# A change to a kernel

A Trainium2 kernel in raw Bass. Each change is traced through the code before it is run; then its result is given, and at the end why.

## The inputs

The reference program's inputs, by name, type and shape:

~~~text
x: float32 [16, 128, 256]
ctx_2048: float32 [16, 128, 256]
mask_BxS2_ff1: float32 [16, 128]
L0_attn_Wq: float32 [256, 256]
L0_attn_bq: float32 [256]
L0_attn_Bq: float32 [16, 256]
L0_attn_Aq: float32 [256, 16]
L0_attn_Wk: float32 [256, 256]
L0_attn_bk: float32 [256]
L0_attn_Bk: float32 [16, 256]
L0_attn_Ak: float32 [256, 16]
L0_attn_Wv: float32 [256, 256]
L0_attn_bv: float32 [256]
L0_attn_Bv: float32 [16, 256]
L0_attn_Av: float32 [256, 16]
L0_attn_Wo: float32 [256, 256]
L0_attn_bo: float32 [256]
L0_attn_Bo: float32 [16, 256]
L0_attn_Ao: float32 [256, 16]
L0_xattn_ssm_kernel: float32 [16, 256]
L0_xattn_D: float32 [16]
L0_ffn_W: float32 [256, 256]
L0_ffn_gate_w: float32 [8, 256]
L0_ffn_A: float32 [8, 16, 256]
L0_ffn_B: float32 [8, 256, 16]
L1_attn_W_K: float32 [16, 128, 256]
L1_attn_W_Q: float32 [16, 128, 256]
L1_attn_W_V: float32 [16, 128, 256]
L1_attn_W_O: float32 [256, 2048]
L1_xattn_Wq: float32 [256, 256]
L1_xattn_bq: float32 [256]
L1_xattn_Wk: float32 [256, 256]
L1_xattn_bk: float32 [256]
L1_xattn_Wv: float32 [256, 256]
L1_xattn_bv: float32 [256]
L1_xattn_Wqf: float32 [64, 16]
L1_xattn_Wkf: float32 [64, 16]
L1_xattn_Wo: float32 [256, 256]
L1_xattn_bo: float32 [256]
L1_ffn_sim_matrix: float32 [256, 32]
L1_ffn_gates: float32 [32]
L1_ffn_w_q: float32 [32, 64, 256]
L1_ffn_w_k: float32 [32, 64, 256]
L1_ffn_w_v: float32 [32, 64, 256]
L1_ffn_o_weights: float32 [32, 64, 256]
~~~

## The kernel

This version passes the check below. Parts that the changes do not touch are left out, as marked.

~~~python
from contextlib import ExitStack
from dataclasses import dataclass
import concourse.bass as bass
from concourse import mybir
F32 = mybir.dt.float32
F32R = mybir.dt.float32r
ALU = mybir.AluOpType
ACT = mybir.ActivationFunctionType
AX = mybir.AxisListType.X
P = 128
NB = 16
G = 4
NG = NB // G
D = 256
DC = D // P
# ... lines 16 to 21 left out
        self.eng, self.sem, self.it, self.per, self.n = eng, sem, it, per, 0
# ... lines 23 to 45 left out
class Norm:
    def __init__(self, pr, ctx):
        nc = pr.nc
        self.nc, self.pr = nc, pr
        sb = lambda n, shape, dt: ctx.enter_context(nc.sbuf_tensor(f"norm_{n}", shape, dt))
        self.stats = sb("stats", [P, G, 6], F32)
# ... lines 52 to 59 left out
        self.s_xn = sem("xn_ready")
        self.s_tr = sem("xT_in_psum")
        self.s_hi = sem("xT_hi_ready")
        self.s_lo = sem("xT_ready")
    def enter_stage(self, stage, split_stages, banks):
        self.base, self.split_base, self.banks = stage * NG, split_stages * NG, banks
    def done(self, it):
        return it + (self.base + 1)
    def split(self, it):
        return it + (self.split_base + 1)
# ... lines 70 to 80 stand in the diff
        for j in range(G):
            last = nc.vector.bn_aggr(self.meanvar[:, j, :], self.stats[:, j, :])
# ... lines 83 to 96 stand in the diff
            .then_inc(self.s_pool, 1)
    def turn_chunk(self, pe, it, c, bank):
        for j in range(G):
            last = self.nc.tensor.transpose(bank[:, j * P:(j + 1) * P], self.xn[:, j, c * P:(c + 1) * P],
                                            self.pr.ident[:])
        last.then_inc(self.s_tr, 1)
    def hi_chunk(self, act, it, c, bank, hi):
        act.wait_ge(self.s_tr, DC * (self.done(it) - 1) + c + 1)
        self.nc.scalar.copy(hi[:, c, :], bank[:, :]).then_inc(self.s_hi, 1)
    def lo_chunk(self, dve, it, c, bank, hi, lo):
        dve.wait_ge(self.s_hi, DC * (self.done(it) - 1) + c + 1)
        self.nc.vector.tensor_tensor(lo[:, c, :], bank[:, :], hi[:, c, :].bitcast(F32), ALU.subtract)\
            .then_inc(self.s_lo, 1)
    def tensor_transpose(self, pe, it):
        pe.wait_ge(self.s_xn, self.done(it))
        for c in range(DC):
            self.turn_chunk(pe, it, c, self.banks[c])
    def scalar_hi(self, act, it, out=None):
        for c in range(DC):
            self.hi_chunk(act, it, c, self.banks[c], self.xT[0] if out is None else out)
# ... lines 117 to 119 left out
def stage_lora_attention(pr):
    nc, io, x, banks = pr.nc, pr.io, pr.x, pr.banks
    H, HD, R = 16, 16, 16
    RG = 4
    U = G * RG
    N = NG * U
    LORA = 0.5
    b_p, b_s, b_t, b_v = banks[0:2], banks[2:6], banks[6], banks[7]
    with ExitStack() as ctx:
        sb = lambda n, shape, dt=F32: ctx.enter_context(nc.sbuf_tensor(f"la_{n}", shape, dt))
        sem = lambda n: pr.sem(f"la_{n}")
        norm = pr.norm
# ... lines 132 to 143 left out
        VW = 2 * HD
        at = 2 * GH * NPAIR
        v = pr.shared[:, at:at + 2 * G * H * VW].rearrange("p (i j h c) -> p i j h c", i=2, j=G, h=H)
# ... lines 147 to 150 left out
        at += 2 * G * H * VW
        prob, probT = [pr.shared[:, at + 4 * P * n:at + 4 * P * (n + m)].rearrange("p (i s k) -> p i s k", i=m, s=4)
                       for n, m in ((0, NP), (NP, 2))]
        oT = (sb("oT_hi", [P, 2, DC, P], F32R), sb("oT_lo", [P, 2, DC, P], F32R))
# ... lines 155 to 159 left out
        q_ps, q_ok = sem("q_in_psum"), sem("q_ready")
        k_ps, k_ok = sem("k_in_psum"), sem("k_ready")
        v_ps, v_ok = sem("v_in_psum"), sem("v_ready")
        s_ps, max_ok, exp_ok = sem("scores_in_psum"), sem("negmax_ready"), sem("exps_ready")
        r_ok, prob_ok = sem("rsum_ready"), sem("probs_ready")
        t_ps, t_ok = sem("probsT_in_psum"), sem("probsT_ready")
        av_ps, ot_hi, ot_lo = sem("oT_in_psum"), sem("oT_hi_ready"), sem("oT_ready")
        o_ps, x_ok = sem("out_in_psum"), sem("x_updated")
        v_zero = sem("v_cleared")
# ... lines 169 to 179 stand in the diff
            if count > 0:
                eng.wait_ge(event, count)
        def load_x(eng, t):
            eng.dma_start(x[:, t * G:(t + 1) * G, :],
                          io["x"][t * G:(t + 1) * G].rearrange("b t d -> t b d")).then_inc(pr.x_loaded[t], 16)
# ... lines 185 to 199 left out
        def _(pool):
# ... lines 201 to 203 left out
            def add_bias(t, j):
                pool.wait_ge(norm.s_xn, norm.done(t))
# ... lines 206 to 213 left out
            FIRST = N - U - len(PIECES)
# ... lines 215 to 219 left out
            norm.pool_rstd(pool, 1)
            pool.wait_ge(bias_ok, 1)
            for j in range(G):
                add_bias(0, j)
            normalise(0)
# ... lines 225 to 231 stand in the diff
                if FIRST <= n < FIRST + len(PIECES):
# ... lines 233 to 239 stand in the diff
            def q_or_k(t, m, n, bank, done, parts=range(DC)):
                for c in parts:
                    last = product(nc, bank[:, :], pair(w, slice(None), n, c, slice(m * P, m * P + P)),
                                   pair(xT[t % 2], slice(None), c), c == 0, c == DC - 1)
                if c == DC - 1:
                    last.then_inc(done, 1)
# ... lines 246 to 254 left out
            def turn_x(t, c, bank):
                pe.wait_ge(norm.s_xn, norm.done(t))
                norm.turn_chunk(pe, t, c, bank)
            def scores(n):
                t = n // U
                if n % U == 0:
                    pe.wait_ge(q_ok, DC * (t + 1))
                    pe.wait_ge(k_ok, DC * (t + 1))
                for d in range(2):
                    wait(pe, exp_ok, n + d - RG + 1)
                for s in range(4):
                    m, e = divmod(s, 2)
                    for d in range(2):
                        j, r = divmod((n + d) % U, RG)
# ... lines 269 to 274 left out
            def turn(n):
                pe.wait_ge(prob_ok, n + 1)
                wait(pe, t_ok, n)
                for s in range(4):
                    last = nc.tensor.transpose(b_t[:, s * P:(s + 1) * P], prob[:, n % NP, s, :], pr.ident[:])
                last.then_inc(t_ps, 1)
            def weigh(n):
                t = n // U
                j, r = divmod(n % U, RG)
# ... lines 284 to 292 stand in the diff
            def project(b):
                g, j = divmod(b, G)
                pe.wait_ge(ot_lo, b + 1)
                wait(pe, x_ok, b)
                if j == 0 and g + 1 < NG:
                    pe.wait_ge(q_ok, DC * (g + 1) + 2)
                if j == 2 and g + 1 < NG:
                    pe.wait_ge(v_ok, 2 * (g + 1) + 1)
                for c in range(DC):
                    ins = product(nc, b_p[1][:, 0:D], pair(oT, slice(None), b % 2, c), pair(w, slice(None), 3, c),
                                  c == 0, c == DC - 1)
                ins.then_inc(o_ps, 1)
            def extra(g, u):
                t = g + 1
                if t == NG:
                    return
                if u == 0:
                    if g == 0:
                        pe.wait_ge(norm.s_lo, DC * norm.split(0) + 1)
                    else:
                        pe.wait_ge(v_ok, 2 * g + 2)
                    turn_x(t, 1, b_p[0])
                elif u == 1:
                    pe.wait_ge(norm.s_lo, DC * norm.split(t))
                    q_or_k(t, 0, 0, b_p[0], q_ps)
                elif u == 3:
                    pe.wait_ge(q_ok, DC * t + 1)
                    q_or_k(t, 0, 1, b_p[0], k_ps, (0,))
                elif u == 5:
                    pe.wait_ge(v_ok, 2 * t)
                    wait(pe, x_ok, G * g)
                    q_or_k(t, 1, 0, b_p[1], q_ps)
                elif u == 7:
                    q_or_k(t, 0, 1, b_p[0], k_ps, (1,))
                elif u == 9:
                    pe.wait_ge(k_ok, DC * t + 1)
                    q_or_k(t, 1, 1, b_p[0], k_ps)
                elif u == 10 and t + 1 < NG:
                    pe.wait_ge(k_ok, DC * t + 2)
                    turn_x(t + 1, 0, b_p[0])
                elif u == 11:
                    if t + 1 < NG:
                        pe.wait_ge(norm.s_lo, DC * norm.split(t) + 1)
                    else:
                        pe.wait_ge(k_ok, DC * t + 2)
                    values(t, 1, b_p[0], (0,))
                elif u == 13:
                    pe.wait_ge(x_ok, G * g + 2)
                    values(t, 0, b_p[1])
                elif u == 15:
                    values(t, 1, b_p[0], (1,))
# ... lines 344 to 357 left out
            pe.wait_ge(norm.s_lo, DC * norm.split(0))
            pe.wait_ge(w_lo, 2)
            for m in range(DC):
                q_or_k(0, m, 0, b_p[m], q_ps)
            pe.wait_ge(w_lo, 3)
            for m in range(DC):
                pe.wait_ge(q_ok, m + 1)
                q_or_k(0, m, 1, b_p[m], k_ps)
# ... lines 366 to 370 left out
            pe.wait_ge(v_ok, 1)
            turn_x(1, 0, b_p[0])
            pe.wait_ge(w_lo, 4)
            pe.wait_ge(bias_ok, 1)
            for n in range(N + ADD_AT):
                g, u = divmod(n, U)
                if n < N:
                    turn(n)
                    if n % 2 == 0 and n + RG < N:
                        scores(n + RG)
                if 1 <= n <= N:
                    weigh(n - 1)
                b = batch_due(n, PROJECT_AT)
                if b is not None:
                    project(b)
                if n < N:
                    extra(g, u)
        @block.scalar
        def _(act):
            act.dma_start(pr.ident[:], io["ident"]).then_inc(loaded, 16)
            act.dma_start(v_bias[:], io["l0_v_bias"]).then_inc(loaded, 16)
            act.dma_start(out_bias[:], io["l0_o_bias"]).then_inc(loaded, 16)
            act.dma_start(qk_bias[:], io["l0_qk_bias"]).then_inc(loaded, 16)
            act.dma_start(parity[:], io["parity"]).then_inc(loaded, 16)
            def keep_q(t, m, bank):
                act.wait_ge(q_ps, DC * t + m + 1)
                for e in range(2):
                    last = nc.scalar.activation(q[:, t % 2, e, m, :], bank[:, :], ACT.Identity,
                                                bias=q_bias[:, e, m:m + 1], scale=parity[:, e:e + 1])
                last.then_inc(q_ok, 1)
# ... lines 401 to 404 left out
            def keep_v(t, half, bank):
                act.wait_ge(v_ps, 2 * t + half + 1)
                wait(act, av_ps, U * (t - 1))
                src = bank[:, :].rearrange("p (j h e d) -> p j h e d", j=2, e=2, d=HD)
                own = v[:, t % 2, 2 * half:2 * half + 2].rearrange("p j (h e) c -> p j h e c", e=2)
                for e in range(2):
                    last = nc.scalar.copy(own[:, :, :, e, e * HD:(e + 1) * HD], src[:, :, :, e])
                last.then_inc(v_ok, 1)
            def exps(n):
                act.wait_ge(max_ok, n + 1)
                wait(act, t_ps, n - NP + 1)
                for s in range(4):
                    last = nc.scalar.activation(prob[:, n % NP, s, :], b_s[n % RG][:, s * P:(s + 1) * P], ACT.Exp,
                                                bias=negmax[:, n % NS, s:s + 1],
                                                accum_out=sums[:, n % NS, s:s + 1])
                last.then_inc(exp_ok, 1)
# ... lines 421 to 427 stand in the diff
                if u == 0 and 0 < g:
                    keep_v(g, 1, b_p[0])
                if t == NG:
                    return
                if u == 1:
                    norm.hi_chunk(act, t, 1, b_p[0], xT[t % 2][0])
                elif u == 2:
                    keep_q(t, 0, b_p[0])
                elif u == 6:
                    keep_q(t, 1, b_p[1])
                elif u == 8:
                    keep_k(t, 0, b_p[0])
                elif u == 10:
                    keep_k(t, 1, b_p[0])
                elif u == 11 and t + 1 < NG:
                    norm.hi_chunk(act, t + 1, 0, b_p[0], xT[(t + 1) % 2][0])
                elif u == 14:
                    keep_v(t, 0, b_p[1])
            for m, n in enumerate((0, 1, 2, 3)):
                act.wait_ge(w_f32, ORDER.index(n) + 1)
                nc.scalar.copy(w[0][:, n], w_raw[:, n]).then_inc(w_hi, 1)
# ... lines 449 to 452 left out
            for m in range(DC):
                keep_q(0, m, b_p[m])
# ... lines 455 to 462 left out
            for n in range(N + ADD_AT):
                g, u = divmod(n, U)
                b = batch_due(n, HI_AT)
                if b is not None:
                    keep_o(b)
                if n < N:
                    extra(g, u)
                if n + 2 < N:
                    exps(n + 2)
        @block.vector
        def _(dve):
            def row_max(n):
                dve.wait_ge(s_ps, n + 1)
                nc.vector.tensor_reduce(negmax[:, n % NS, :], b_s[n % RG][:, :].rearrange("p (s k) -> p s k", s=4),
# ... lines 477 to 480 left out
            def keep_probT(n):
                dve.wait_ge(t_ps, n + 1)
                wait(dve, av_ps, n - 1)
                nc.vector.tensor_copy(probT[:, n % 2, :, :], b_t[:, :].rearrange("p (s k) -> p s k", s=4))\
# ... lines 485 to 510 stand in the diff
            dve.wait_ge(pr.x_loaded[0], 16)
            norm.vector_norm(dve, 0)
            dve.wait_ge(loaded, 16 * NLOAD)
            for m, n in enumerate(ORDER):
                dve.wait_ge(w_ps, m + 1)
# ... lines 516 to 529 left out
            dve.wait_ge(pr.x_loaded[1], 16)
# ... lines 531 to 536 left out
            for n in range(N + ADD_AT + 1):
                g, u = divmod(n, U)
                if n + 1 < N:
                    inverse_sums(n + 1)
                if n + 3 < N:
# ... lines 542 to 547 left out
                if b is not None:
                    o_rest(b)
                if n < N:
                    keep_probT(n)
                b = batch_due(n, ADD_AT)
                if b is not None:
                    update(b)
                if n < N:
                    extra(g, u)
CONV_H, CONV_C = 16, 8
NPAIR = CONV_C * (CONV_C + 1) // 2
# ... lines 559 to 562 left out
def conv_products(pr, eng, i, distances=range(1, CONV_C)):
    own = conv_input(pr, i)
    for d in distances:
        last = eng.tensor_tensor(pr.kk[:, :, :, OFF[d]:OFF[d] + CONV_C - d], own[:, :, :, 0:CONV_C - d],
                                 own[:, :, :, d:CONV_C], ALU.mult)
# ... lines 568 to 575 left out
def stage_long_conv(pr):
# ... lines 577 to 581 left out
    N = G * NPAIR
# ... lines 583 to 586 left out
    with ExitStack() as ctx:
        sb = lambda n, shape, dt=F32: ctx.enter_context(nc.sbuf_tensor(f"lc_{n}", shape, dt))
        sem = lambda n: pr.sem(f"lc_{n}")
        norm = pr.norm
# ... lines 591 to 600 left out
        yq_ok, slot_ps, x_ok = sem("yq_ready"), sem("slot_turned"), sem("x_updated")
# ... lines 602 to 631 left out
        def _(pe):
            def conv(i):
# ... lines 634 to 637 left out
                for g, heads in enumerate(GROUPS):
# ... lines 639 to 641 left out
                    for n, h in enumerate(heads):
                        cols = slice(n * N, (n + 1) * N)
# ... lines 644 to 654 left out
            def sum_slots(i):
                if i == NG - 1:
                    pe.wait_ge(c_ok, NG * NGR)
                elif i > 0:
                    pe.wait_ge(x_ok, i * G)
                own = sum_banks(i)
                for s in range(C):
                    pe.wait_ge(yq_ok, i * C + s + 1)
                    for j in range(G):
                        for half in range(HALF):
                            first = (half * G + j) * H
                            last = nc.tensor.matmul(
                                own[j // 2][:, (j % 2) * D + half * P:(j % 2) * D + half * P + P],
                                yq[:, s, first:first + H, :], pr.ident[:], is_transpose=True,
# ... lines 669 to 680 left out
        def _(act):
# ... lines 682 to 685 left out
            def keep_conv(i):
# ... lines 687 to 689 left out
                for g, heads in enumerate(GROUPS):
                    act.wait_ge(c_ps, i * NGR + g + 1)
                    for half in range(HALF):
                        src = b_c[2 * (g % 2) + half][:, 0:len(heads) * N]
                        dst = buf[:, half].rearrange("p (b h) n -> p h b n", h=H)[:, heads[0]:heads[-1] + 1]
                        ins = nc.scalar.copy(dst, src.rearrange("p (h b n) -> p h b n", b=G, n=NPAIR))
# ... lines 696 to 700 left out
            nc.scalar.copy(pr.le_w[0], pr.le_w32[:]).then_inc(pr.le_hi, 1)
            nc.scalar.copy(pr.le_u[0][:], pr.le_u32[:]).then_inc(pr.le_hi, 1)
# ... lines 703 to 709 left out
            for j in range(G):
                nc.scalar.copy(sums[:, j, :], b_x[j // 2][:, (j % 2) * D:(j % 2) * D + D]).then_inc(sums_ok, 1)
            norm.scalar_hi(act, NG)
        @block.vector
        def _(dve):
            def add_sums(i):
                dve.wait_ge(slot_ps, (i + 1) * C)
                for j in range(G):
                    nc.vector.tensor_tensor(x[:, i * G + j, :], sum_banks(i)[j // 2][:, (j % 2) * D:(j % 2) * D + D],
                                            x[:, i * G + j, :], ALU.add).then_inc(x_ok, 1)
# ... lines 720 to 723 left out
            def apply(it):
                dve.wait_ge(norm.s_tr, DC * norm.done(it - 1))
                norm.vector_apply(dve, it)
# ... lines 727 to 742 left out
            norm.vector_stats(dve, 1)
            apply(1)
            for i in range(NG - 1):
# ... lines 746 to 748 left out
                if i + 2 < NG:
                    vector_pairs(i + 2)
                    norm.vector_stats(dve, i + 2)
# ... lines 752 to 756 left out
            dve.wait_ge(x_ok, G)
            norm.vector_stats(dve, NG)
# ... lines 759 to 761 left out
            dve.wait_ge(x_ok, 2 * G)
            norm.vector_stats(dve, NG + 1)
# ... lines 764 to 768 left out
def split_high(pr, n, b, raw):
    return pr.nc.scalar.copy(wide_part(pr.wide[n][0][:], n, b), raw)
# ... lines 771 to 773 left out
def stage_lora_experts(pr):
    nc, io, x, banks = pr.nc, pr.io, pr.x, pr.banks
    E, R, ALPHA, LOW = 8, 16, 16.0, -1e30
    W = D + E * R + E
    b_p, b_o, b_h = banks[0:2], banks[2:6], banks[6:8]
    w, up = pr.le_w, pr.le_u
    with ExitStack() as ctx:
        sb = lambda n, shape, dt=F32: ctx.enter_context(nc.sbuf_tensor(f"le_{n}", shape, dt))
        sem = lambda n: pr.sem(f"le_{n}")
        norm = pr.norm
# ... lines 784 to 807 left out
        o_ps, x_ok = sem("out_in_psum"), sem("x_updated")
# ... lines 809 to 850 left out
        def _(pe):
            def products(it, batches):
                pe.wait_ge(norm.s_lo, DC * norm.split(it))
                for j in batches:
# ... lines 855 to 861 left out
            def turn_input(it):
                pe.wait_ge(norm.s_lo, DC * norm.split(it - 1))
# ... lines 864 to 873 left out
            def expand(it):
                pe.wait_ge(h_lo, it + 1)
                for j in range(G):
                    if it == 3:
                        pe.wait_ge(out_kept, j + 1)
                    elif it > 0:
                        pe.wait_ge(x_ok, (it - 1) * G + j + 1)
                    product(nc, b_o[j][:, 0:D], pair(hT, slice(None), it % 2, slice(j * P, j * P + P)),
                            (up[0][:], up[1][:]), True, True).then_inc(o_ps, 1)
            first, rest = range(2), range(2, G)
            products(0, first)
            turn_input(1)
            products(0, rest)
            products(1, first)
            turn_input(2)
            products(1, rest)
            products(2, first)
# ... lines 891 to 907 left out
        def _(act):
            def keep_h(it, j):
                act.wait_ge(p_ps, it * G + j + 1)
                nc.scalar.copy(h[:, it * G + j, :], b_o[j][:, D:D + E * R])
                nc.scalar.copy(logit[:, it * G + j, :], b_o[j][:, D + E * R:W]).then_inc(h_ok, 1)
# ... lines 913 to 930 left out
            for it in range(NG):
# ... lines 932 to 934 left out
                nc.scalar.copy(hT[0][:, it % 2], b_h[it % 2][:, :]).then_inc(h_hi, 1)
            act.wait_ge(wide_lo, 2)
            for j in range(G):
                act.wait_ge(o_ps, 2 * G + j + 1)
                nc.scalar.copy(outs[:, j, :], b_o[j][:, 0:D]).then_inc(out_kept, 1)
            norm.scalar_hi(act, NG)
        @block.vector
        def _(dve):
            def add_main(it, batches):
                for j in batches:
# ... lines 945 to 947 left out
            def apply(it):
                dve.wait_ge(norm.s_tr, DC * norm.done(it - 1))
                norm.vector_apply(dve, it)
# ... lines 951 to 953 left out
            first, rest = range(2), range(2, G)
            apply(1)
            norm.vector_stats(dve, 2)
            add_main(0, first)
# ... lines 958 to 960 left out
            norm.vector_stats(dve, 3)
            add_main(1, first)
# ... lines 963 to 965 left out
            add_main(2, first)
# ... lines 967 to 996 left out
            def add(it):
                for j in range(G):
                    dve.wait_ge(o_ps, it * G + j + 1)
                    nc.vector.tensor_tensor(x[:, it * G + j, :], b_o[j][:, 0:D], x[:, it * G + j, :],
                                            ALU.add).then_inc(x_ok, 1)
# ... lines 1002 to 1007 left out
            dve.wait_ge(x_ok, G)
            norm.vector_stats(dve, NG)
# ... lines 1010 to 1012 left out
            norm.vector_apply(dve, NG)
# ... lines 1014 to 1020 left out
class WideDone:
# ... lines 1022 to 1025 left out
    x_ok: tuple
# ... lines 1027 to 1034 left out
def wide_attention(pr):
    nc, io, x, banks = pr.nc, pr.io, pr.x, pr.banks
    H, HD = 16, 128
    VH = 4
    SCALE = HD ** -0.5
    b_p, b_s, b_t, b_z, b_o = banks[0:2], banks[2:4], banks[4], banks[5], banks[6:8]
    with ExitStack() as ctx:
        sb = lambda n, shape, dt=F32: ctx.enter_context(nc.sbuf_tensor(f"wa_{n}", shape, dt))
        sem = lambda n: pr.sem(f"wa_{n}")
        norm = pr.norm
# ... lines 1045 to 1058 left out
        q_ps, q_ok, k_ps, k_ok = sem("q_in_psum"), sem("q_ready"), sem("k_in_psum"), sem("k_ready")
        v_ps, v_ok = sem("v_in_psum"), sem("v_ready")
# ... lines 1061 to 1065 left out
        o_ps, x_ok = sem("out_in_psum"), sem("x_updated")
# ... lines 1067 to 1112 left out
        def tensor_program(pe, after):
            norm.enter_stage(3, 2, b_p)
            def scores(n, s):
                pe.wait_ge(q_ok, BASE + n + 1)
# ... lines 1117 to 1122 left out
            def project_q(n, h, v_before):
                cols = slice(h * HD, (h + 1) * HD)
                pe.wait_ge(q_ok, BASE + n)
                pe.wait_ge(v_ok, BASE + v_before)
# ... lines 1127 to 1129 left out
                last.then_inc(q_ps, 1)
# ... lines 1131 to 1143 left out
            def values(n, unit, q_before):
                g, j = divmod(unit, G)
                pe.wait_ge(q_ok, BASE + q_before)
                pe.wait_ge(v_ok, BASE + n)
# ... lines 1148 to 1158 left out
            def weigh(it, h):
# ... lines 1160 to 1162 left out
                pe.wait_ge(v_ok, BASE + it * H + G * (g + 1))
# ... lines 1164 to 1168 left out
            def project(it, h):
# ... lines 1170 to 1172 left out
                if h == 0:
                    pe.wait_ge(x_ok, ONE + it * G)
# ... lines 1175 to 1179 left out
            def group(it, last):
                n_v = G
                for t in range(H):
# ... lines 1183 to 1194 left out
                    if turning:
                        pe.wait_ge(norm.s_lo, DC * norm.split(it + 1))
# ... lines 1197 to 1202 left out
                    if t == T_TURN:
                        pe.wait_ge(q_ok, BASE + it * H + H)
                        pe.wait_ge(v_ok, BASE + it * H + H)
# ... lines 1206 to 1208 left out
                    if last and t >= H - 2:
                        pe.wait_ge(norm.s_lo, DC * norm.split(NG))
# ... lines 1211 to 1221 left out
            pe.wait_ge(norm.s_lo, DC * norm.split(0))
# ... lines 1223 to 1234 left out
        def scalar_program(act, after):
# ... lines 1236 to 1243 left out
            def keep_q(n, s):
                act.wait_ge(q_ps, n + 1)
                act.wait_ge(s_ps, BASE + n - 1)
                nc.scalar.copy(q[:, s, :], b_p[0][:, :]).then_inc(q_ok, 1)
# ... lines 1248 to 1250 left out
            def keep_v(it, unit):
# ... lines 1252 to 1257 left out
                nc.scalar.copy(v[:, g % 2, j, :], b_p[0][:, :]).then_inc(v_ok, 1)
            def group(it, last):
                for t in range(H):
                    n = it * H + t
                    early, late = v_units(t, last)
                    if in_range(t + 2, last) and t < H - 2:
                        keep_q(n + 2, t % 2)
                    if in_range(t + 1, last):
                        exps(n + 1, (t + 1) % 2)
                    if t == H - 2 and not last:
                        keep_q(n + 2, t % 2)
# ... lines 1269 to 1276 left out
                    nc.scalar.copy(z[0][:, t % 2, :], b_z[:, :]).then_inc(z_hi, 1)
# ... lines 1278 to 1286 left out
                    if t == H - 1 and not last:
                        keep_q(n + 2, t % 2)
                    if isinstance(it, int) and it == 0 and t in SPLIT_AT:
                        high(SPLIT_AT[t])
            for event in (exp_ok, q_ok, v_ok):
# ... lines 1292 to 1294 left out
            keep_q(0, 0)
# ... lines 1296 to 1298 left out
            keep_q(1, 1)
# ... lines 1300 to 1307 left out
        def vector_program(dve, after):
# ... lines 1309 to 1327 left out
            def group(it, last):
                chain = Chain(dve, chain_s, it, H)
                chain.n = 1
                for t in range(H):
# ... lines 1332 to 1350 left out
                    if t == T_STATS:
                        if last:
                            dve.wait_ge(x_ok, ONE + G)
                        norm.vector_stats(dve, it + 1)
                    if t == T_APPLY:
                        norm.vector_apply(dve, it + 1)
# ... lines 1357 to 1364 left out
                for j in range(G):
                    nc.vector.tensor_tensor(x[:, it * G + j, :], b_o[j // 2][:, (j % 2) * D:(j % 2) * D + D],
                                            x[:, it * G + j, :], ALU.add).then_inc(x_ok, 1)
# ... lines 1368 to 1372 left out
            dve.sem_inc(x_ok, ONE)
# ... lines 1374 to 1380 left out
            first = Chain(dve, chain_s, 0, 1)
            dve.wait_ge(loaded, 16)
            row_max(0, 0, first)
# ... lines 1384 to 1390 left out
    done = WideDone(v_ps=(v_ps, NG * H), max_ok=(max_ok, BASE + NG * H), z_ps=(z_ps, BASE + NG * H),
                    o_ps=(o_ps, BASE + NG * H), x_ok=(x_ok, ONE + NB))
# ... lines 1393 to 1398 left out
        pr.le_w_or_z = (sb(ctx, "le_w_or_z_hi", [P, 2 * GT], F32R), sb(ctx, "le_w_or_z_lo", [P, 2 * GT], F32R))
        pr.le_w = [t[:, 0:DC * W].rearrange("p (c n) -> p c n", c=DC) for t in pr.le_w_or_z]
        pr.le_u = (sb(ctx, "le_u_hi", [P, D], F32R), sb(ctx, "le_u_lo", [P, D], F32R))
        pr.le_order = sb(ctx, "le_order", [P, 8])
# ... lines 1403 to 1415 left out
        pr.wide = [tuple(sb(ctx, f"wide{n}_{part}", [P, WIDE_COLS], F32R) for part in ("hi", "lo"))
                   for n in range(4)]
        pr.wide_v = sb(ctx, "wa_v", [P, 2, 4, 512])
        pr.wide_raw = [pr.wide_v[:, 1, 2 * i:2 * i + 2, :] for i in range(2)]
# ... lines 1420 to 1423 left out
def linear_attention(pr, ctx, wide_done):
    nc, io, x, banks = pr.nc, pr.io, pr.x, pr.banks
    H, HD, F = 16, 16, 64
    RG = 4
    T = H // 2
    VW = 2 * HD
    b_p, b_v, b_f, b_kv, b_nd = banks[0], banks[1], pr.psum[:, 2:2 + RG, :], banks[6], banks[7]
    sb = lambda n, shape, dt=F32: ctx.enter_context(nc.sbuf_tensor(f"li_{n}", shape, dt))
    both = lambda n, shape: (sb(f"{n}_hi", shape, F32R), sb(f"{n}_lo", shape, F32R))
    sem = lambda n: pr.sem(f"li_{n}")
    norm = pr.norm
# ... lines 1435 to 1441 left out
    oT = both("oT", [P, 2, DC, P])
# ... lines 1443 to 1457 left out
    va = sb("va", [P, 2, H, VW])
# ... lines 1459 to 1469 left out
    v_ps, v_ok = sem("v_in_psum"), sem("v_ready")
    kv_ps, kv_ok = sem("kv_in_psum"), sem("kv_ready")
    nd_ps, o_ok = sem("num_den_in_psum"), sem("o_ready")
    den_ok, ot_hi, ot_lo = sem("den_ready"), sem("oT_hi_ready"), sem("oT_ready")
    o_ps, xb_ok, x_ok = sem("out_in_psum"), sem("x_biased"), sem("x_updated")
# ... lines 1475 to 1477 left out
    def wait(eng, event, count):
        if count > 0:
            eng.wait_ge(event, count)
    def features(t, m, r):
        return RG * m + r
# ... lines 1483 to 1499 left out
    def gpsimd_program(pool):
# ... lines 1501 to 1505 left out
        def add_bias(t):
            pool.wait_ge(norm.s_xn, norm.done(t))
# ... lines 1508 to 1513 left out
        pool.wait_ge(norm.s_xn, norm.done(1))
# ... lines 1515 to 1527 left out
    def keep_qT(act, t, m, bank):
        act.wait_ge(qT_ps, DC * t + m + 1)
        wait(act, qf_ps, DC * (t - 1) + m + 1)
        nc.scalar.activation(qT[:, m, :], bank, ACT.Identity, bias=bqk[:, 0, m:m + 1]).then_inc(qT_ok, 1)
    def high_weights(act, i):
        if i == 0:
            act.wait_ge(pr.w_loaded, 16)
        nc.scalar.copy(w[0][:, ORDER[i]], w32[:, ORDER[i]]).then_inc(w_hi, 1)
# ... lines 1536 to 1539 left out
    def high_context(act, t):
# ... lines 1541 to 1544 left out
        wait(act, v_ps, (t - 1) * G)
        wait(act, kT_ps, DC * (t - 1))
        nc.scalar.copy(kt[0][:, t % 2].rearrange("p c (b t) -> p c b t", b=G), kt32[:, :, t * G:(t + 1) * G])\
# ... lines 1548 to 1562 left out
    def tensor_program(pe):
# ... lines 1564 to 1571 left out
        def values(n):
            t, j = divmod(n, G)
            pe.wait_ge(kt_lo, t + 1)
            wait(pe, v_ok, n)
            for c in range(DC):
                last = product(nc, b_v[:, 0:D], pair(kt, slice(None), t % 2, c, slice(j * P, j * P + P)),
                               pair(w, slice(None), V, c), c == 0, c == DC - 1)
            last.then_inc(v_ps, 1)
        def query_features(t, m):
            pe.wait_ge(qT_ok, DC * t + m + 1)
            wait(pe, qf_ok, DC * t + m)
            wait(pe, kf_ok, (t - 1) * G + m + 4 if t else m)
            for r in range(RG):
# ... lines 1585 to 1587 left out
        def key_features(n):
            t, j = divmod(n, G)
            pe.wait_ge(kT_ok, DC * t + DC)
            wait(pe, kf_ok, n)
            wait(pe, qf_ok, DC * (t + 1) if j else DC * t + 1)
            for m in range(DC):
                for r in range(RG):
# ... lines 1595 to 1598 left out
        def key_values(n):
            pe.wait_ge(kf_ok, n + 1)
            pe.wait_ge(v_ok, n + 1)
            wait(pe, kv_ok, n)
            wait(pe, x_ok, n - 1)
            for t in range(T):
                last = nc.tensor.matmul(b_kv[:, t * 2 * VW:(t + 1) * 2 * VW], kp[:, n % 2, t, :],
                                        va[:, n % 2, 2 * t:2 * t + 2, :], start=True, stop=True)
            last.then_inc(kv_ps, 1)
        def numerators_and_denominators(n):
# ... lines 1609 to 1611 left out
            wait(pe, o_ok, n)
            for part in range(2):
                for m in range(DC):
                    for r in range(RG):
                        at = (part * DC + m) * P
                        last = nc.tensor.matmul(b_nd[32 * r:32 * r + 32, at:at + P],
                                                kv[:, n % 2, RG * m + r, part].rearrange("p e d -> p (e d)"),
                                                qp[:, t % 2, RG * m + r, j * P:(j + 1) * P], start=True, stop=True)
            last.then_inc(nd_ps, 1)
        def project(n):
            pe.wait_ge(ot_lo, n + 1)
            pe.wait_ge(kv_ok, min(n + 2, NB))
            wait(pe, x_ok, n)
            for c in range(DC):
                last = product(nc, b_kv[:, 0:D], pair(oT, slice(None), n % 2, c), pair(w, slice(None), O, c),
                               c == 0, c == DC - 1)
            last.then_inc(o_ps, 1)
        def turn_x(it, c):
            pe.wait_ge(norm.s_xn, norm.done(it))
            norm.turn_chunk(pe, it, c, b_p)
        def early(n):
# ... lines 1633 to 1637 left out
            if t < NG and j == 0 and g > 0:
                pe.wait_ge(norm.s_lo, DC * norm.split(t) - 1)
                keys(t, 0, b_p)
            if t < NG and j == 1:
                pe.wait_ge(norm.s_lo, DC * norm.split(t))
# ... lines 1643 to 1650 left out
        def late(n):
            g, j = divmod(n, G)
            t = g + 1
            if t < NG and j == 0:
                wait(pe, kT_ok, DC * t + 1 if g else 0)
                pe.wait_ge(norm.s_lo, DC * norm.split(t) - 1)
# ... lines 1657 to 1682 left out
        pe.wait_ge(*wide_done.x_ok)
# ... lines 1684 to 1709 left out
        pe.wait_ge(v_ok, NB)
        pe.wait_ge(x_ok, NB)
        pe.wait_ge(mix.kept, 3 * DC)
    def scalar_program(act):
# ... lines 1714 to 1717 left out
        def keep_query_features(t, m):
            act.wait_ge(qf_ps, DC * t + m + 1)
            for r in range(RG):
                ins = nc.scalar.activation(qp[:, t % 2, RG * m + r, :], b_f[:, r, :], ACT.Relu)
            ins.then_inc(qf_ok, 1)
        def keep_key_values(n):
            act.wait_ge(kv_ps, n + 1)
            src = b_kv.rearrange("p (t e k d) -> p t e k d", t=T, e=2, k=2)
            for e in range(2):
                rows = slice(F * e, F * e + F)
                ins = nc.scalar.copy(kv[rows, n % 2, :, :, e, :], src[rows, :, e])
            ins.then_inc(kv_ok, 1)
        def keep_den(n):
            act.wait_ge(nd_ps, n + 1)
            wait(act, o_ok, n)
            nc.scalar.activation(den[:], b_nd[:, D:2 * D], ACT.Identity, bias=tiny[:, 0:1]).then_inc(den_ok, 1)
        def keep_o(n):
            act.wait_ge(o_ok, n + 1)
            wait(act, o_ps, n - 1)
            nc.scalar.copy(oT[0][:, n % 2], o[:]).then_inc(ot_hi, 1)
# ... lines 1738 to 1778 left out
    def vector_program(dve):
        enter()
        def keep_values(n):
            dve.wait_ge(v_ps, n + 1)
            wait(dve, kv_ps, n - 1)
            nc.vector.tensor_tensor(va[:, n % 2, :, 0:HD], b_v[:, 0:D].rearrange("p (h d) -> p h d", h=H),
                                    v_bias[:].rearrange("p (h d) -> p h d", h=H), ALU.add).then_inc(v_ok, 1)
        def keep_key_features(n):
            dve.wait_ge(kf_ps, n + 1)
            wait(dve, kv_ps, n - 1)
# ... lines 1789 to 1791 left out
        def divide(n, chain):
            dve.wait_ge(den_ok, n + 1)
            chain.done(nc.vector.reciprocal(rden[:], den[:]))
            wait(dve, ot_hi, n)
            nc.vector.tensor_tensor(o[:].rearrange("p c t -> p (c t)"), b_nd[:, 0:D], rden[:], ALU.mult)\
                .then_inc(o_ok, 1)
        def o_rest(n):
            dve.wait_ge(ot_hi, n + 1)
            nc.vector.tensor_tensor(oT[1][:, n % 2], o[:], oT[0][:, n % 2].bitcast(F32), ALU.subtract)\
                .then_inc(ot_lo, 1)
        def update(n):
            dve.wait_ge(xb_ok, n // G + 1)
            dve.wait_ge(o_ps, n + 1)
            nc.vector.tensor_tensor(x[:, n, :], b_kv[:, 0:D], x[:, n, :], ALU.add).then_inc(x_ok, 1)
        chain = Chain(dve, chain_s, 0, NB)
        low_weights(dve, 2)
        norm.vector_stats(dve, 1)
# ... lines 1809 to 1813 left out
        norm.vector_apply(dve, 1)
# ... lines 1815 to 1817 left out
        for n in range(NB):
# ... lines 1819 to 1834 left out
            if n > NB - G:
                dve.wait_ge(x_ok, n)
                mix.vector_tail_stats(n - 1 - (NB - G))
            if t + 1 < NG and j == 1:
                norm.vector_stats(dve, t + 1)
            if t + 1 < NG and j == 2:
                norm.vector_apply(dve, t + 1)
# ... lines 1842 to 1845 left out
            if n == 2 * G + 1:
                dve.wait_ge(x_ok, G)
                norm.vector_stats(dve, NG)
            if n == 2 * G + 2:
                norm.vector_apply(dve, NG)
            if n == 2 * G + 3:
                dve.wait_ge(x_ok, 2 * G)
                norm.vector_stats(dve, NG + 1)
            if n == 3 * G:
                dve.wait_ge(norm.s_tr, DC * norm.done(NG))
                norm.vector_apply(dve, NG + 1)
            if n == 3 * G + 1:
                dve.wait_ge(x_ok, 3 * G)
                norm.vector_stats(dve, NG + 2)
            if n == 3 * G + 2:
                dve.wait_ge(norm.s_tr, DC * norm.done(NG + 1))
                norm.vector_apply(dve, NG + 2)
        mix.vector_tail_var(dve, 0, 3, 1)
        update(NB - 1)
        dve.wait_ge(x_ok, NB)
# ... lines 1866 to 1875 left out
class ExpertMix:
    E, H, K = 32, 64, 16
    RG = P // E
    LOW = -3e38
    def __init__(self, pr, ctx, w, xT):
        nc = pr.nc
        self.nc, self.pr = nc, pr
        E, H, RG = self.E, self.H, self.RG
# ... lines 1884 to 1888 left out
        self.stats = sb("stats", [P, G, 6])
# ... lines 1890 to 1898 left out
        self.row_group = sb("row_group", [P, 2 * RG])
# ... lines 1900 to 1908 left out
        self.route = sb("route", [NB, RG, E])
        self.routeT = sb("routeT", [P, 2, RG, NB])
# ... lines 1911 to 1913 left out
        self.s_rstd, self.s_xn, self.s_tr = sem("tail_rstd_ready"), sem("tail_xn_ready"), sem("tail_xT_in_psum")
# ... lines 1915 to 1921 left out
        self.v_ok = [sem("mix_v_kept_act"), sem("mix_v_kept_vec")]
        self.o_ok = [sem("mix_o_kept_act"), sem("mix_o_kept_vec")]
        self.h_ps, self.h_ok = sem("hT_in_psum"), [sem("hT_kept_act"), sem("hT_kept_vec")]
        self.out_ps, self.x_ok, self.stored = sem("out_in_psum"), sem("x_updated"), sem("stored")
# ... lines 1926 to 1937 left out
    def sync_stores(self, sp):
        x, out = self.pr.x, self.pr.io["out"]
        for g in range(NG):
            sp.wait_ge(self.x_ok, 2 * g + 2)
# ... lines 1942 to 1972 left out
    def vector_tail_stats(self, j):
        self.nc.vector.bn_stats(self.stats[:, j, :], self.pr.x[:, NB - G + j, :]).then_inc(self.s_stats, 1)
    def vector_tail_var(self, dve, first, last, n):
        dve.wait_ge(self.s_stats, last)
        for j in range(first, last):
            ins = self.nc.vector.bn_aggr(self.meanvar[:, j, :], self.stats[:, j, :])
        ins.then_inc(self.s_aggr, 1)
        dve.wait_ge(self.s_aggr, n)
        self.nc.vector.tensor_scalar(self.rstd[:, first:last], self.meanvar[:, first:last, 1], EPS, None, ALU.add)\
            .then_inc(self.s_var, 1)
    def vector_tail_apply(self, dve, first, last, n):
        dve.wait_ge(self.s_rstd, n)
        for j in range(first, last):
# ... lines 1986 to 1988 left out
        ins.then_inc(self.s_xn, 1)
# ... lines 1990 to 1992 left out
    def v_banks(self, n):
        c, half = divmod(n, 2)
        own = self.pr.banks[n].rearrange("p (h g b) -> p h g b", h=8, g=self.RG)
        for r in range(2):
            out = self.wvT[:, c, :, r].rearrange("p b (g h) -> p h g b", g=self.RG)[:, 8 * half:8 * half + 8]
            yield out, own
    def o_bank(self, n):
        out = self.wo.rearrange("p b (q i) -> p i q b", q=self.RG)[:, 8 * n:8 * n + 8]
# ... lines 2001 to 2008 left out
    def tensor_program(self, pe):
        nc, pr, banks = self.nc, self.pr, self.pr.banks
        E, H = self.E, self.H
        ident, norm, xT, rep = pr.ident, pr.norm, self.xT, self.rep
# ... lines 2013 to 2018 left out
        pe.wait_ge(self.s_xn, 1)
# ... lines 2020 to 2023 left out
        pe.wait_ge(self.s_xn, 2)
# ... lines 2025 to 2085 left out
        norm = self.pr.norm
# ... lines 2087 to 2091 left out
    def scalar_program(self, act):
# ... lines 2093 to 2101 left out
        nc.scalar.copy(self.xT[:, :, NB - 1, :], late).then_inc(self.kept, 1)
        act.wait_ge(self.exp_in, 1)
        nc.scalar.activation(self.weight[:], self.gated[:], ACT.Exp, bias=self.small[:, 0:1]).then_inc(self.exp_ok, 1)
        for n in (0, 2):
# ... lines 2106 to 2108 left out
            last.then_inc(self.v_ok[0], 1)
        for n in (0, 2):
            act.wait_ge(self.o_ps, n + 1)
            nc.scalar.copy(*self.o_bank(n)).then_inc(self.o_ok[0], 1)
        for n in (0, 2):
            act.wait_ge(self.h_ps, n + 1)
            nc.scalar.copy(*self.h_bank(n)).then_inc(self.h_ok[0], 1)
    def vector_program(self, dve):
        nc, x, banks = self.nc, self.pr.x, self.pr.banks
        E, RG = self.E, self.RG
# ... lines 2119 to 2162 left out
        for n in (1, 3):
# ... lines 2164 to 2166 left out
            last.then_inc(self.v_ok[1], 1)
# ... lines 2168 to 2173 left out
        for g in range(NG):
            for half in range(2):
                dve.wait_ge(self.out_ps, 2 * g + half + 1)
                own = x[:, G * g:G * g + G, P * half:P * half + P]
                nc.vector.tensor_tensor(own, banks[(4, 6, 0, 2)[g] + half].rearrange("p (b d) -> p b d", b=G), own,
                                        ALU.add).then_inc(self.x_ok, 1)
# ... lines 2180 to 2219 left out
def build(nc, io, stages):
    pr = Program(nc, io)
    with ExitStack() as ctx:
        pr.x = ctx.enter_context(nc.sbuf_tensor("x", [P, NB, D], F32))
        pr.ident = ctx.enter_context(nc.sbuf_tensor("ident", [P, P], F32))
        pr.wait_slot = ctx.enter_context(nc.sbuf_tensor("wait_slot", [1, 1], F32))
        pr.minus_half = ctx.enter_context(nc.sbuf_tensor("minus_half", [P, G], F32))
        pr.psum = ctx.enter_context(nc.psum_tensor("bank", [P, 8, 512], F32))
        pr.banks = [pr.psum[:, n, :] for n in range(8)]
        pr.norm = Norm(pr, ctx)
        pr.h_or_w = ctx.enter_context(nc.sbuf_tensor("h_or_w", [P, 2 * DC * D + 2 * 512], F32))
        pr.x_loaded = [pr.sem(f"x_loaded{t}") for t in range(NG)]
        pr.const_ok = pr.sem("consts_ready")
        pr.conv_loaded = nc.alloc_semaphore(name="conv_consts_loaded")
        pr.le_loaded = nc.alloc_semaphore(name="le_weights_loaded")
        pr.le_hi = nc.alloc_semaphore(name="le_weights_hi")
        pr.w_loaded = nc.alloc_semaphore(name="li_w_loaded")
        pr.wide_in = nc.alloc_semaphore(name="wide_early_loaded")
# ... lines 2238 to 2307 left out
~~~

## The check

Each version is built for the chip and then run in the instruction-level simulator with its race detector on. The run must end, and the outputs must be finite and agree with the reference within bounds. A version can fail by a data race, a semaphore race, a deadlock, NaN or inf, wrong values, a read of memory that it has not written, or a refusal by the build. The simulator fills memory that was never written with NaN and refuses most reads of bytes that still belong to an earlier tile.

## Change 1, to the kernel above

~~~diff
--- before.py
+++ after.py
@@ -70,11 +70,14 @@
     def vector_norm(self, dve, it):
         self.vector_stats(dve, it)
         self.vector_apply(dve, it)
-    def vector_stats(self, dve, it):
+    def vector_stats_first(self, it):
+        for j in range(G // 2):
+            self.nc.vector.bn_stats(self.stats[:, j, :], self.pr.x[:, it % NG * G + j, :])
+    def vector_stats(self, dve, it, first=0):
         nc, x = self.nc, self.pr.x
         g = it % NG if isinstance(it, int) else it
         chain = Chain(dve, self.s_chain, self.base + it, 2)
-        for j in range(G):
+        for j in range(first, G):
             last = nc.vector.bn_stats(self.stats[:, j, :], x[:, g * G + j, :])
         chain.done(last)
         nc.vector.memset(self.pr.wait_slot[:], 0.0)
@@ -83,14 +86,15 @@
         chain.done(last)
         chain.close()
         nc.vector.tensor_scalar(self.rstd[:], self.meanvar[:, :, 1], EPS, None, ALU.add).then_inc(self.s_var, 1)
-    def vector_apply(self, dve, it):
+    def vector_apply(self, dve, it, batches=range(G)):
         nc, x = self.nc, self.pr.x
         g = it % NG if isinstance(it, int) else it
         dve.wait_ge(self.s_pool, self.done(it))
-        for j in range(G):
+        for j in batches:
             last = nc.vector.tensor_scalar(self.xn[:, j, :], x[:, g * G + j, :], self.meanvar[:, j, 0:1],
                                            self.rstd[:, j:j + 1], ALU.subtract, ALU.mult)
-        last.then_inc(self.s_xn, 1)
+        if G - 1 in batches:
+            last.then_inc(self.s_xn, 1)
     def pool_rstd(self, pool, it):
         pool.wait_ge(self.s_var, self.done(it))
         self.nc.gpsimd.tensor_tensor(self.rstd[:], self.rstd[:], self.pr.minus_half[:], ALU.pow)\
@@ -169,11 +173,13 @@
         lora_loaded = sem("lora_loaded")
         NLOAD = 6
         block = ctx.enter_context(nc.Block())
-        STATS_AT, APPLY_AT, BIAS_AT = 3, 6, 10
+        STATS_AT, RSTD_AT, APPLY_AT, BIAS_AT = 3, 5, 7, 10
         HI_AT, PROJECT_AT, ADD_AT = RG + 1, RG + 3, RG + 4
         ORDER = (2, 0, 1, 3)
         def head(r, s):
             return (r // 2) * 8 + 2 * s + r % 2
+        def oT_bank(b):
+            return b_v[:, b % 2 * D:b % 2 * D + D]
         def batch_due(n, after):
             return (n - after) // RG if n >= after and (n - after) % RG == 0 and n - after < N else None
         def wait(eng, event, count):
@@ -225,7 +231,7 @@
             for n in range(N - 1):
                 g, u = divmod(n, U)
                 normalise(n + 1)
-                if g + 2 < NG and u == STATS_AT:
+                if g + 2 < NG and u == RSTD_AT:
                     norm.pool_rstd(pool, g + 2)
                 if g + 1 < NG and BIAS_AT <= u < BIAS_AT + G:
                     add_bias(g + 1, u - BIAS_AT)
@@ -233,7 +239,7 @@
                     if n == FIRST:
                         pool.wait_ge(pr.conv_loaded, 16 * 4)
                     conv_piece(*PIECES[n - FIRST])
-                if g == NG - 1 and u == STATS_AT:
+                if g == NG - 1 and u == RSTD_AT:
                     norm.pool_rstd(pool, NG)
         @block.tensor
         def _(pe):
@@ -284,9 +290,9 @@
                 pe.wait_ge(t_ok, n + 1)
                 if r == 0:
                     pe.wait_ge(v_ok, 2 * t + j // 2 + 1)
-                    wait(pe, ot_lo, n // RG)
+                    wait(pe, ot_lo, n // RG - 1)
                 for s in range(4):
-                    last = nc.tensor.matmul(b_v[VW * s:VW * s + VW, r // 2 * P:r // 2 * P + P],
+                    last = nc.tensor.matmul(oT_bank(n // RG)[VW * s:VW * s + VW, r // 2 * P:r // 2 * P + P],
                                             v[:, t % 2, j, head(r, s), :], probT[:, n % 2, s, :],
                                             start=(r == 0), stop=(r == RG - 1), skip_group_check=True)
                 last.then_inc(av_ps, 1)
@@ -421,7 +427,7 @@
             def keep_o(b):
                 act.wait_ge(av_ps, RG * (b + 1))
                 wait(act, o_ps, b - 1)
-                nc.scalar.copy(oT[0][:, b % 2, :, :], b_v[:, 0:D].rearrange("p (c t) -> p c t", c=DC))\
+                nc.scalar.copy(oT[0][:, b % 2, :, :], oT_bank(b).rearrange("p (c t) -> p c t", c=DC))\
                     .then_inc(ot_hi, 1)
             def extra(g, u):
                 t = g + 1
@@ -485,26 +491,28 @@
                     .then_inc(t_ok, 1)
             def o_rest(b):
                 dve.wait_ge(ot_hi, b + 1)
-                nc.vector.tensor_tensor(oT[1][:, b % 2, :, :], b_v[:, 0:D].rearrange("p (c t) -> p c t", c=DC),
+                nc.vector.tensor_tensor(oT[1][:, b % 2, :, :], oT_bank(b).rearrange("p (c t) -> p c t", c=DC),
                                         oT[0][:, b % 2, :, :].bitcast(F32), ALU.subtract).then_inc(ot_lo, 1)
             def update(b):
                 dve.wait_ge(xb_ok, b + 1)
                 dve.wait_ge(o_ps, b + 1)
                 nc.vector.tensor_tensor(x[:, b, :], b_p[1][:, 0:D], x[:, b, :], ALU.add).then_inc(x_ok, 1)
             def extra(g, u):
-                t = g + 1
-                if t + 1 < NG:
+                due = g + 2 if g + 2 < NG else NG if g == NG - 1 else None
+                if due is not None:
                     if u == STATS_AT:
-                        dve.wait_ge(pr.x_loaded[t + 1], 16)
-                        norm.vector_stats(dve, t + 1)
+                        if due < NG:
+                            dve.wait_ge(pr.x_loaded[due], 16)
+                        else:
+                            dve.wait_ge(x_ok, G)
+                        norm.vector_stats_first(due)
+                    if u == STATS_AT + 1:
+                        norm.vector_stats(dve, due, G // 2)
                     if u == APPLY_AT:
-                        norm.vector_apply(dve, t + 1)
-                if t == NG:
-                    if u == STATS_AT:
-                        dve.wait_ge(x_ok, G)
-                        norm.vector_stats(dve, NG)
-                    if u == APPLY_AT:
-                        norm.vector_apply(dve, NG)
+                        norm.vector_apply(dve, due, range(G // 2))
+                    if u == APPLY_AT + 1:
+                        norm.vector_apply(dve, due, range(G // 2, G))
+                else:
                     if u == 0:
                         dve.wait_ge(pr.conv_loaded, 16 * 4)
                     add_skip(pr, (u,))
~~~

### Trace

1. Hunks, in order.
 - `Norm`: new `vector_stats_first` runs `bn_stats` on j=0,1 into `stats`. `vector_stats` gains `first`. `vector_apply` gains `batches` and raises `s_xn` only when batch G-1 is included.
 - Attention constants: `STATS_AT` 3, new `RSTD_AT` 5, `APPLY_AT` 6 to 7, and new `oT_bank(b)`, which is columns 0:256 or 256:512 of `b_v` (bank 7).
 - Pool: both `pool_rstd` calls move from u=3 to u=5.
 - PE `weigh`: output goes to `oT_bank(n // RG)`, and the wait becomes `ot_lo >= n//RG - 1`.
 - ACT `keep_o` and DVE `o_rest` read `oT_bank(b)`.
 - DVE `extra`: statistics at u=3 and 4, apply at u=7 and 8, selected by `due`. `add_skip` moves under `else`.

2. Split statistics. At u=3 the DVE writes `stats[:,0:2]`. At u=4 `vector_stats(dve, due, G // 2)` writes j=2,3, and `chain.done(last)` is attached to j=3. The DVE queue is strict FIFO, so `bn_stats` for j=0,1 is issued a whole loop trip earlier. Are those two writes complete before `bn_aggr` reads them? The original had the same shape for j=0..2 behind the j=3 signal, and here the distance is larger, with `keep_probT` of the next trip between them. The Trainium skill asks for a semaphore or one intervening DVE op for a same-engine read after write, and both are present. `Chain` is still built with count 2 and is used once per statistic, so its numbers do not move.

3. Which statistics run? g=0 gives due=2, g=1 gives due=3, g=2 gives None (4 is not below 4), and g=3 gives due=4. The old code ran t+1=2 and 3 for g=0 and 1, then NG at g=3. The set and the `x_loaded[due]` indices match. For due=4, `it % NG` is 0 and the wait `x_ok >= G` comes first, so x[0:4] is final.

4. Pool and DVE handshake. The DVE raises `s_var` in trip u=4. Pool waits for it in trip u=5, after `normalise(n + 1)`. The DVE waits on `s_pool` in trip u=7. Can this be a cycle? Pool trip 5 first needs work for n+1=6, whose `inverse_sums(6)` is in DVE trip 5. The DVE then reaches trip 7 needing only Pool trip 5. No cycle. `s_var` and `s_pool` still rise once per iteration.

5. Split apply. `range(2)` does not contain 3, so nothing is raised at u=7. `range(2,4)` does, so `s_xn` rises once at u=8 after all four batches. PE reads the new `xn` in `turn_x(t + 1, 0, ...)` at u=10 behind `norm.s_xn`. The old `xn` is last read by `turn_x(t,1,...)` at u=0. The overwrite now comes one trip later than before, so any chain that ordered it still does. `add_bias(g+1)` works on the previously applied group. Default callers pass `range(G)`, which contains 3.

6. Written bits in `weigh`. Batch b, r=0 writes columns 0:128 of its half with `start=True`; r=1 adds there; r=2 writes columns 128:256 with `start=False`; r=3 adds. Does r=2 in the upper half find clear bits? By the Trainium skill's PSUM page a first matmul clears the entire 2 KiB bank over the quadrants it writes, so r=0 at s=0..3 clears all four quadrants for both halves. r=2 then overwrites. The clear also hits the bits of batch b-1's half, but its group ended at r=3 and matmuls complete in order, and clearing leaves the data. Values stay right.

7. Byte reuse of a half. Batch 2 (n=8) writes half 0, last read by batch 0. The wait is `ot_lo >= 1`, which is raised by `o_rest(0)` after `ot_hi`. For b=15 the wait is 14, covering batch 13. At b=0 and 1 the count is at most 0 and is skipped, with nothing earlier in that half. The byte-level overwrite is ordered.

8. Bank-level access. Are PE writes to bank 7 still kept from the readers of bank 7? Take b=0. `keep_o(0)` waits `av_ps >= 4`, raised by `weigh(3)` in PE trip 4, and it sits in ACT trip 5. `weigh(4)` sits in PE trip 5 and writes `b_v[32s:32s+32, 256:384]`. Its waits are `t_ok >= 5`, the `v_ok` count (1 here), and an `ot_lo` count of 0, which is skipped. The old wait was `ot_lo >= 1`.

9. Another chain might still order them. `turn(5)` needs `prob_ok >= 6`, hence `exps(5)`, from ACT trip 3. `scores(8)` in PE trip 4 needs `exp_ok` up to 6, also ACT trip 3. `t_ok >= 5` comes from `keep_probT(4)` in DVE trip 4, whose own wait is `av_ps >= 3`. `project(0)` does wait for `ot_lo >= 1`, but it is due at n=7. In PE trip 5 nothing leads back to ACT trip 5. After `weigh(3)`, `keep_o(0)` reading columns 0:256 on all 128 partitions and `weigh(4)` writing columns 256:384 on all four quadrants are therefore unordered. `o_rest(0)` stands in the same relation, and PE can meet it too. At b=8, `weigh(36)` waits only for `ot_lo >= 8`, so `keep_o(8)`, waiting on `av_ps >= 36`, is again free to overlap.

10. Do disjoint columns save it? The Trainium skill's PSUM page says a TensorE write and a ScalarE or VectorE read on one bank × quadrant collide even at disjoint columns, with an error and mostly wrong reads, and tells authors to guard by bank × quadrant rather than address. The printed code elsewhere respects this: the linear stage's `values` waits `v_ok, n` before reusing `b_v[:, 0:D]` although the other half of that bank is idle, and `divide` waits for `den_ok` before touching the bank ACT reads. The removed `ot_lo` count was the guard here.

11. `add_skip`. The old lines were in the `if t == NG` body, so they ran at g=3, n=48..63. The `else` of `due is not None` is g=2 only, so they now run at n=32..47. All 16 values of u are still covered, once each. The wait on `conv_loaded` moves with them. Pool's `conv_piece` occupies FIRST..47 with `FIRST = N - U - len(PIECES)`, so the two now overlap in time where before the pieces came almost wholly earlier. Whether they share bytes depends on the bodies of `add_skip` and `conv_piece`, which are left out, as is the gate on the conv DMAs. No finding is placed here.

12. Weighing. The norm splits, the written bits and the half reuse close. The unclosed place is bank 7: PE writes one half while ACT or DVE reads the other, on the same quadrants, with no ordering from the first batch change on. That is a PSUM bank conflict. The remaining doubt is whether the detector judges by bank or by bytes. The unseen overlap of `add_skip` with Pool would point to the same class. The forecast is a data race reported at the `weigh` / `keep_o` pair.

Verdict before the run: it fails with a data race (chance of passing: 27 in 100).

### Result

The version failed with a data race.

~~~text
PsumBankConflict: PSUM bank conflict (core 0): PE WRITE(bank) and the earlier Activation READ(bank) both use PSUM bank 7, partitions 0-31, and nothing orders them: the earlier instruction is Activation instruction #54 and engine PE is only synchronized with Activation instructions through #49.
Prior Instruction I-1813 : ACT TensorCopy wait:S[la_oT_in_psum]>=4 out=[dt.float32r@la_oT_hi_set:[[512, 128], [1, 256]]] in=[dt.float32@bank_set+3584:[[4096, 128], [1, 256]]]  update:S[la_oT_hi_ready]++1
Current Instruction I-468 :  PE Matmult wait:S[la_v_ready]>=1 out=[dt.float32@bank_set+3840:[[4096, 32], [1, 128]]] in=[dt.float32@v_or_conv_set+10240:[[13824, 128], [1, 128]], dt.float32@v_or_conv_set+5120:[[13824, 128], [1, 32]]] start_tensor_calc=True stop_tensor_calc=False tile_size=(128, 32) tile_position=(0, 0) 
~~~

## Trying a fix

Steps 8 to 10 found this fault. PE I-468 is `weigh(4)`, writing at 3840, columns 256:384 of bank 7; Activation I-1813 is `keep_o(0)`, instruction #54, reading from 3584. PE knows Activation only through #49. The count `n // RG - 1` must again cover the preceding batch.

~~~diff
--- before.py
+++ after.py
@@ -291,5 +291,5 @@
                 if r == 0:
                     pe.wait_ge(v_ok, 2 * t + j // 2 + 1)
-                    wait(pe, ot_lo, n // RG - 1)
+                    wait(pe, ot_lo, n // RG)
                 for s in range(4):
                     last = nc.tensor.matmul(oT_bank(n // RG)[VW * s:VW * s + VW, r // 2 * P:r // 2 * P + P],
~~~

Batch b's first write now waits for `o_rest(b - 1)`, which follows `keep_o(b - 1)` through `ot_hi`, so both readers of bank 7 precede it. The halves, the split statistics and the split apply stay. The kernel before the change had this count at the same trips, so no cycle is expected. The main risk is a second fault hidden so far: `add_skip` now runs in the third group beside Pool's `conv_piece`, and their bodies are left out. Chance of passing: 66 in 100.

The patched version passed the check.

The pass confirms that the restored `ot_lo` count cures the bank fault and ends without deadlock; the patched version was not run on a chip. It gives up the overlap of one batch's `weigh` with the reads of the other half, so the `oT_bank` halves remain without that use. The split statistics, the split apply and the earlier `add_skip` passed along with it, though no run tested them alone.

## Why change 1 failed

The rule is that two engines may not use one PSUM bank × quadrant unordered, even at different columns. It comes from the message and the Trainium skill's PSUM page. Before the change, `wait(pe, ot_lo, n // RG)` kept these lines in order.

A chip would be exposed too if the accesses overlap in time: the skill page gives `PSUM_COLLISION` and mostly wrong reads. That is not run here.

The trace in hindsight. Steps 8 to 10 decided it and predicted the reported pair.

Step 10's two examples do not support "The printed code elsewhere respects this". `values` rewrites the same columns 0:D that `keep_values` reads, and `divide` needs `den_ok` for `den` itself, so both waits are needed for data and show nothing about banks. The skill page carries the step.

The result settles the doubt in step 12: a bank conflict is reported although the bytes are disjoint. Step 12 also feared the same class of fault from `add_skip`. The patched version keeps that move and passed, so the check reported nothing there; the left-out bodies still hide why.

To carry over. When a PSUM buffer is double-buffered by halves of one bank and its reuse wait is loosened, check that each write is still ordered, one way or the other, against every other engine's access to the other half in the same quadrants. Disjoint columns do not separate engines within one bank × quadrant.
